# A change to a kernel

A Trainium2 kernel in raw Bass. Each change is traced through the code before it is run; then its result is given, and at the end why.

## The reference

~~~python
import numpy as np
import jax
import jax.numpy as jnp
def _softmax(x, axis=-1):
    return jax.nn.softmax(x, axis=axis)
def _gelu(x):
    return jax.nn.gelu(x, approximate=True)
def _silu(x):
    return jax.nn.silu(x)
def _sigmoid(x):
    return jax.nn.sigmoid(x)
def _layernorm(x, axis=-1, eps=1e-05):
    m = jnp.mean(x, axis=axis, keepdims=True)
    v = jnp.var(x, axis=axis, keepdims=True)
    return (x - m) / jnp.sqrt(v + eps)
def _scatter_add(tgt, idx, src, axis=0):
    return tgt.at[idx].add(src)
def _segment_sum(src, seg, n):
    return jax.ops.segment_sum(src, seg, n)
kernel_name = 'mk_seq_postln_d1_jaxref_r4_e7b352'
def setup_inputs(seed: int=0):
    np.random.seed(seed)
    _w = jnp.asarray
    def _L0_attn_setup():
        import jax, jax.numpy as jnp
        import numpy as np
        import math
        B, T, C = (64, 128, 256)
        LAYER_ID, N_LAYER = (6, 12)
        def _wkv(w, u, k, v):
            b, t, c = k.shape
            def step(carry, kv):
                aa, bb, pp = carry
                kt, vt = kv
                ww = u + kt
                q = jnp.maximum(pp, ww)
                e1 = jnp.exp(pp - q)
                e2 = jnp.exp(ww - q)
                y = (e1 * aa + e2 * vt) / (e1 * bb + e2)
                ww2 = pp + w
                q2 = jnp.maximum(ww2, kt)
                e1 = jnp.exp(ww2 - q2)
                e2 = jnp.exp(kt - q2)
                return ((e1 * aa + e2 * vt, e1 * bb + e2, q2), y)
            init = (jnp.zeros((b, c), k.dtype), jnp.zeros((b, c), k.dtype), jnp.full((b, c), -1e+38, k.dtype))
            _, ys = jax.lax.scan(step, init, (jnp.swapaxes(k, 0, 1), jnp.swapaxes(v, 0, 1)))
            return jnp.swapaxes(ys, 0, 1)
        key = jax.random.key(seed)
        k1, k2, k3, k4, k5 = jax.random.split(key, 5)
        r01 = LAYER_ID / N_LAYER
        r10 = 1.0 - r01
        i = jnp.arange(C, dtype=jnp.float32)
        ddd = i / C
        time_decay = -5.0 + 8.0 * (i / (C - 1)) ** (0.7 + 1.3 * r01)
        zigzag = ((jnp.arange(C) + 1) % 3 - 1).astype(jnp.float32) * 0.5
        time_first = jnp.full((C,), math.log(0.3), jnp.float32) + zigzag
        time_mix_k = (ddd ** r10).reshape(1, 1, C)
        time_mix_v = (ddd ** r10 + 0.3 * r01).reshape(1, 1, C)
        time_mix_r = (ddd ** (0.5 * r10)).reshape(1, 1, C)
        x = jax.random.normal(k1, (B, T, C), jnp.float32)
        Wk = jax.random.normal(k2, (C, C), jnp.float32) * 0.02
        Wv = jax.random.normal(k3, (C, C), jnp.float32) * 0.02
        Wr = jax.random.normal(k4, (C, C), jnp.float32) * 0.02
        Wo = jax.random.normal(k5, (C, C), jnp.float32) * 0.02
        return {'x': x, 'time_decay': time_decay, 'time_first': time_first, 'time_mix_k': time_mix_k, 'time_mix_v': time_mix_v, 'time_mix_r': time_mix_r, 'Wk': Wk, 'Wv': Wv, 'Wr': Wr, 'Wo': Wo}
    _L0_attn_in = _L0_attn_setup()
    def _L0_ffn_setup():
        import jax, jax.numpy as jnp
        import numpy as np
        DIM = 256
        HIDDEN = 768
        SCALE = 1.0 / 127.0
        def _dequant(w_int, dtype):
            return w_int.astype(dtype) * jnp.asarray(SCALE, dtype)
        key = jax.random.key(seed)
        k_x, k_g, k_u, k_d = jax.random.split(key, 4)
        x = jax.random.normal(k_x, (4, 512, DIM), dtype=jnp.float32)
        w_gate = jax.random.randint(k_g, (HIDDEN, DIM), -127, 128, dtype=jnp.int32)
        w_up = jax.random.randint(k_u, (HIDDEN, DIM), -127, 128, dtype=jnp.int32)
        w_down = jax.random.randint(k_d, (DIM, HIDDEN), -127, 128, dtype=jnp.int32)
        return {'x': x, 'w_gate': w_gate, 'w_up': w_up, 'w_down': w_down}
    _L0_ffn_in = _L0_ffn_setup()
    _d = {'L0_attn_x': _L0_attn_in['x'], 'L0_attn_time_decay': _L0_attn_in['time_decay'], 'L0_attn_time_first': _L0_attn_in['time_first'], 'L0_attn_time_mix_k': _L0_attn_in['time_mix_k'], 'L0_attn_time_mix_v': _L0_attn_in['time_mix_v'], 'L0_attn_time_mix_r': _L0_attn_in['time_mix_r'], 'L0_attn_Wk': _L0_attn_in['Wk'], 'L0_attn_Wv': _L0_attn_in['Wv'], 'L0_attn_Wr': _L0_attn_in['Wr'], 'L0_attn_Wo': _L0_attn_in['Wo'], 'L0_ffn_w_gate': _L0_ffn_in['w_gate'], 'L0_ffn_w_up': _L0_ffn_in['w_up'], 'L0_ffn_w_down': _L0_ffn_in['w_down']}
    _x0 = _d['L0_attn_x']
    _d['L0_attn_x'] = jax.random.normal(jax.random.fold_in(jax.random.key(seed), 1), (1, 4096, 256), dtype=_x0.dtype)
    del _x0
    return _d
def reference(L0_attn_x, L0_attn_time_decay, L0_attn_time_first, L0_attn_time_mix_k, L0_attn_time_mix_v, L0_attn_time_mix_r, L0_attn_Wk, L0_attn_Wv, L0_attn_Wr, L0_attn_Wo, L0_ffn_w_gate, L0_ffn_w_up, L0_ffn_w_down):
    def _L0_attn_ref(x, time_decay, time_first, time_mix_k, time_mix_v, time_mix_r, Wk, Wv, Wr, Wo):
        import jax, jax.numpy as jnp
        import numpy as np
        import math
        B, T, C = (64, 128, 256)
        LAYER_ID, N_LAYER = (6, 12)
        def _wkv(w, u, k, v):
            b, t, c = k.shape
            def step(carry, kv):
                aa, bb, pp = carry
                kt, vt = kv
                ww = u + kt
                q = jnp.maximum(pp, ww)
                e1 = jnp.exp(pp - q)
                e2 = jnp.exp(ww - q)
                y = (e1 * aa + e2 * vt) / (e1 * bb + e2)
                ww2 = pp + w
                q2 = jnp.maximum(ww2, kt)
                e1 = jnp.exp(ww2 - q2)
                e2 = jnp.exp(kt - q2)
                return ((e1 * aa + e2 * vt, e1 * bb + e2, q2), y)
            init = (jnp.zeros((b, c), k.dtype), jnp.zeros((b, c), k.dtype), jnp.full((b, c), -1e+38, k.dtype))
            _, ys = jax.lax.scan(step, init, (jnp.swapaxes(k, 0, 1), jnp.swapaxes(v, 0, 1)))
            return jnp.swapaxes(ys, 0, 1)
        xx = jnp.pad(x, ((0, 0), (1, 0), (0, 0)))[:, :-1]
        xk = x * time_mix_k + xx * (1.0 - time_mix_k)
        xv = x * time_mix_v + xx * (1.0 - time_mix_v)
        xr = x * time_mix_r + xx * (1.0 - time_mix_r)
        k = jnp.einsum('btc,dc->btd', xk, Wk)
        v = jnp.einsum('btc,dc->btd', xv, Wv)
        sr = jax.nn.sigmoid(jnp.einsum('btc,dc->btd', xr, Wr))
        w = -jnp.exp(time_decay)
        rwkv = sr * _wkv(w, time_first, k, v)
        return jnp.einsum('btc,dc->btd', rwkv, Wo)
    def _L0_ffn_ref(x, w_gate, w_up, w_down):
        import jax, jax.numpy as jnp
        import numpy as np
        DIM = 256
        HIDDEN = 768
        SCALE = 1.0 / 127.0
        def _dequant(w_int, dtype):
            return w_int.astype(dtype) * jnp.asarray(SCALE, dtype)
        wg = _dequant(w_gate, x.dtype)
        wu = _dequant(w_up, x.dtype)
        wd = _dequant(w_down, x.dtype)
        gate = jnp.einsum('bsd,hd->bsh', x, wg)
        up = jnp.einsum('bsd,hd->bsh', x, wu)
        h = jax.nn.silu(gate) * up
        return jnp.einsum('bsh,dh->bsd', h, wd)
    x = L0_attn_x
    x = _layernorm(x + _L0_attn_ref(x, L0_attn_time_decay, L0_attn_time_first, L0_attn_time_mix_k, L0_attn_time_mix_v, L0_attn_time_mix_r, L0_attn_Wk, L0_attn_Wv, L0_attn_Wr, L0_attn_Wo), axis=-1)
    x = _layernorm(x + _L0_ffn_ref(x, L0_ffn_w_gate, L0_ffn_w_up, L0_ffn_w_down), axis=-1)
    return x
_drawn_inputs = setup_inputs
def setup_inputs(seed=0):
    import zlib
    import numpy as np
    out = dict(_drawn_inputs(seed))
    spreads = {}
    factors = {'L0_attn_time_first': 8.0,
     'L0_attn_time_mix_k': 8.0,
     'L0_attn_time_mix_v': 5.546,
     'L0_attn_time_mix_r': 8.0,
     'L0_attn_Wk': 8.0,
     'L0_attn_Wr': 8.0}
    for name, (base, spread) in spreads.items():
        noise = np.random.default_rng([zlib.crc32(name.encode()), seed]).standard_normal(out[name].shape)
        drawn = base * np.exp(spread * noise) if base else spread * noise
        out[name] = jnp.asarray(drawn.astype(out[name].dtype))
    for name, factor in factors.items():
        out[name] = (out[name] * factor).astype(out[name].dtype)
    return out
~~~

## The kernel

This version passes the check below. Parts that the changes do not touch are left out, as marked.

~~~python
import concourse.bass as bass
from concourse import mybir
from contextlib import ExitStack
def rwkv_swiglu_kernel(nc: bass.Bass, xT: bass.AP, x: bass.AP, params: bass.AP, wk: bass.AP, wv: bass.AP,
                       wr: bass.AP, wo: bass.AP, wg: bass.AP, wu: bass.AP, wd: bass.AP, out: bass.AP):
    f32 = mybir.dt.float32
    f32r = mybir.dt.float32r
    i32 = mybir.dt.int32
    ALU = mybir.AluOpType
    ACT = mybir.ActivationFunctionType
    P = 128
    T, C = x.shape
    H = wd.shape[0]
    N = 512
    NC = T // N + 1
    CH = C // P
    NT = N // P
    NM = H // P
    NP = NM - 2
    NH = 3
    SCALE = 1.0 / 127.0
    EPS = 1e-5
    EXACT = 4096.0
    START = -1e38
    DECAY, FIRST, MIX = 0, 1, 2
    K, V, R = range(3)
    IN_NEW, IN_OLD, OUT_OLD, OUT_NEW = range(4)
    xT_v = xT.rearrange("(h p) t -> p h t", p=P)
    x_v = x.rearrange("(n p) c -> p n c", p=P)
    out_v = out.rearrange("(n p) c -> p n c", p=P)
    ctx = ExitStack()
    with ctx:
        def sb(name, shape, dt=f32):
            return ctx.enter_context(nc.sbuf_tensor(name, shape, dt))
        def ps(name, shape):
            return ctx.enter_context(nc.psum_tensor(name, shape, f32))
        def sem(name):
            return ctx.enter_context(nc.semaphore(name))
        xt = sb("xt", [P, CH, N + 1])
        xt0 = sb("xt0", [P, CH, N // 2 + 1])
        xrow = sb("xrow", [P, NT, C])
        par = sb("par", [P, 5, CH])
        decay = sb("decay", [P, CH])
        neg_decay = sb("neg_decay", [P, CH])
        eps = sb("eps", [P, 1])
        wkT = sb("wkT", [P, CH, C])
        wrT = sb("wrT", [P, CH, C])
        wvT = sb("wvT", [P, CH, C])
        woT = sb("woT", [P, CH, C])
        wg_i = sb("wg_i", [P, CH, H], i32)
        wu_i = sb("wu_i", [P, CH, H], i32)
# ... lines 52 to 64 left out
        ident = sb("ident", [P, P])
        dx = sb("dx", [P, CH, N])
        mix = sb("mix", [P, 3, CH, N])
        pmax = sb("pmax", [P, CH, N + 1])
        state = sb("state", [P, 2, CH, N + 1])
        gap = sb("gap", [P, CH, N])
        wts = sb("wts", [P, 4, CH, N])
        kv = sb("kv", [P, CH, N])
        num = sb("num", [P, CH, N])
        num2 = sb("num2", [P, CH, N])
        den = sb("den", [P, CH, N])
        recv = sb("recv", [P, CH, N])
        rwkv = sb("rwkv", [P, CH, N])
# ... lines 78 to 102 left out
        bank_a = ps("bank_a", [P, 2, N])
        bank_b = ps("bank_b", [P, 2, N])
        bank_c = ps("bank_c", [P, 2, N])
        bank_d = ps("bank_d", [P, 2, N])
# ... lines 107 to 116 left out
        xt0_in = sem("xt0_in")
        xt_in = sem("xt_in")
        xrow_in = sem("xrow_in")
        stored = sem("stored")
        decay_exp = sem("decay_exp")
        decay_ready = sem("decay_ready")
        consts_ready = sem("consts_ready")
        zeros_ready = sem("zeros_ready")
        ident_zero = sem("ident_zero")
        ident_ready = sem("ident_ready")
        state_zero = sem("state_zero")
        wg_ready = sem("wg_ready")
        wu_ready = sem("wu_ready")
# ... lines 130 to 146 left out
        k_ready = sem("k_ready")
# ... lines 148 to 151 left out
        gap_ready = sem("gap_ready")
        args_ready = sem("args_ready")
        wts_ready = sem("wts_ready")
        state_carried = sem("state_carried")
        bb_ready = sem("bb_ready")
        kv_ready = sem("kv_ready")
        aa_ready = sem("aa_ready")
        den_part = sem("den_part")
        den_ready = sem("den_ready")
        num_parts = sem("num_parts")
        num_ready = sem("num_ready")
        ln_ready = sem("ln_ready")
        rec_ready = sem("rec_ready")
        recv_ready = sem("recv_ready")
# ... lines 166 to 195 left out
        def first(c):
            return isinstance(c, int) and c == 0
        def last(c):
            return isinstance(c, int) and c == NC - 1
        def steps(c):
            return N // 2 if isinstance(c, int) and c in (0, NC - 1) else N
        def start(c):
            return 0 if first(c) else c * N - N // 2
        def x1_of(c):
            return x1_last if last(c) else x1
        def gate_bank(c):
            return bank_c if last(c) else bank_a
        def up_bank(c):
            return bank_d if last(c) else bank_b
        def halved(c):
            return N // steps(c)
        def share(c, i, h):
            return CH + 1 if isinstance(c, int) and (c, i, h) == (2, R, 0) else 1
        @block.sync
        def _(sp):
            def rows(c):
                return bass.ds(0 if first(c) else c * NT - NT // 2, steps(c) // P)
            def load_xt(c):
                if not (isinstance(c, int) and c == 1):
                    sp.wait_ge(mixed, (c - 1) * (3 * CH))
                sp.dma_start(xt[:, :, 0:steps(c) + 1],
                             xT_v[:, :, bass.ds(start(c), steps(c) + 1)]).then_inc(xt_in, 16)
            def load_xrow(c):
                if not first(c):
                    sp.wait_ge(res1_ready, c * 2)
                sp.dma_start(xrow[:, 0:steps(c) // P, :],
                             x_v[:, rows(c), :]).then_inc(xrow_in, 16)
            def store(c):
                sp.wait_ge(y_ready, c * NT + NT)
                sp.dma_start(out_v[:, rows(c), :], y[:, 0:steps(c) // P, :]).then_inc(stored, 16)
            def store_half(c, b):
                sp.wait_ge(y_ready, c * NT + 2 * b + 2)
                sp.dma_start(out_v[:, bass.ds(c * NT - NT // 2 + 2 * b, 2), :],
                             y[:, 2 * b:2 * b + 2, :]).then_inc(stored, 16)
            def store_last():
                c = NC - 1
                sp.wait_ge(y_last_ready, steps(c) // P)
                sp.dma_start(out_v[:, rows(c), :], y_last[:, :, :]).then_inc(stored, 16)
            sp.dma_start(xt0[:, :, :], xT_v[:, :, 0:steps(0) + 1]).then_inc(xt0_in, 16)
            sp.dma_start(wkT[:, :, :], wk.rearrange("(h p) d -> p h d", p=P)).then_inc(wk_in, 16)
            load_xt(1)
            sp.dma_start(wg_i[:, :, :], wg.rearrange("(h p) n -> p h n", p=P)).then_inc(wg_in, 16)
            sp.dma_start(wu_i[:, :, :], wu.rearrange("(h p) n -> p h n", p=P)).then_inc(wu_in, 16)
            sp.dma_start(wd_i[:, :, :], wd.rearrange("(m p) c -> p m c", p=P)).then_inc(wd_in, 16)
            sp.dma_start(woT[:, :, :], wo.rearrange("(h p) d -> p h d", p=P)).then_inc(wo_in, 16)
            load_xrow(0)
            load_xt(2)
            load_xrow(1)
            def loads_and_store(c):
                load_xt(c)
                load_xrow(c - 1)
                store(c - 3)
            loads_and_store(3)
            with sp.Fori(4, NC - 1) as c:
                loads_and_store(c)
            loads_and_store(NC - 1)
            load_xrow(NC - 1)
            store(NC - 3)
            store_half(NC - 2, 0)
            store_half(NC - 2, 1)
            store_last()
            sp.wait_ge(stored, 16 * (NC + 1))
        @block.gpsimd
        def _(pool):
            def diff(c, h):
                if h == 0:
                    pool.wait_ge(xt_in, c * 16)
                n = steps(c)
                nc.gpsimd.tensor_tensor(dx[:, h, 0:n], xt[:, h, 1:n + 1], xt[:, h, 0:n],
                                        ALU.subtract).then_inc(dx_ready, 1)
            def mixing(c, i, h):
                pool.wait_ge(dx_scaled, (c - 1) * (3 * CH) + (i * CH + h + 1))
                n = steps(c)
                nc.gpsimd.tensor_tensor(mix[:, i, h, 0:n], mix[:, i, h, 0:n], xt[:, h, 0:n],
                                        ALU.add).then_inc(mixed, share(c, i, h))
            def numerator(c, h):
                pool.wait_ge(num_parts, c * CH + (h + 1))
                n = steps(c)
                nc.gpsimd.tensor_tensor(num[:, h, 0:n], num[:, h, 0:n], num2[:, h, 0:n],
                                        ALU.add).then_inc(num_ready, 1)
            def low_part(c, m):
                pool.wait_ge(hhi_ready, c * NM + (m + 1))
                if not first(c):
                    pool.wait_ge(ffn_ready, c * 2)
                n = steps(c)
                nc.gpsimd.tensor_tensor(hlo[:, m, 0:n], hid[:, m % NH, 0:n], hhi[:, m, 0:n].bitcast(f32),
                                        ALU.subtract).then_inc(hlo_ready, 1)
            def mix_v2():
                pool.wait_ge(dx_scaled, 3 * CH)
                diff(2, 0)
                diff(2, 1)
                pool.wait_ge(v_ready, 2 * CH)
                for h in range(CH):
                    pool.wait_ge(dx_ready, CH + h + 1)
                    nc.gpsimd.tensor_scalar(mix[:, V, h, :], dx[:, h, :], par[:, MIX + V, h:h + 1], None,
                                            ALU.mult).then_inc(v2_scaled, 1)
                    pool.wait_ge(v2_scaled, h + 1)
                    nc.gpsimd.tensor_tensor(mix[:, V, h, :], mix[:, V, h, :], xt[:, h, 0:N],
                                            ALU.add).then_inc(v2_mixed, 1)
            def mix_chunk(c, which=range(3)):
                if not (isinstance(c, int) and c == 2):
                    diff(c, 0)
                    diff(c, 1)
                for i in which:
                    for h in range(CH):
                        mixing(c, i, h)
            def round_(j, ffn, nxt):
# ... lines 308 to 316 left out
                if nxt:
                    mix_chunk(j + 1, (K, R) if isinstance(j, int) and j == 1 else range(3))
            nc.gpsimd.memset(ident[:, :], 0.0).then_inc(ident_zero, 1)
            pool.wait_ge(ident_zero, 1)
            nc.gpsimd.affine_select(out=ident[:, :], in_=ident[:, :], compare_op=ALU.not_equal, fill=1.0, base=0,
                                    pattern=[[-1, P]], channel_multiplier=1).then_inc(ident_ready, 1)
            for h in range(CH):
                pool.wait_ge(r0_scaled, h + 1)
                nc.gpsimd.tensor_tensor(mix0[:, R, h, :], mix0[:, R, h, :], xt0[:, h, 0:steps(0)],
                                        ALU.add).then_inc(r0_mixed, 1)
            mix_chunk(1)
            pool.wait_ge(wd_in, 16)
            nc.gpsimd.tensor_copy(wd_r[:, :, :], wd_i[:, :, :]).then_inc(wd_ready, 1)
            mix_v2()
            pool.wait_ge(wide_ready, 1)
            any_wide = pool.value_load(wide[0:1, 0:1], min_val=0, max_val=1)
            with pool.If(any_wide == 1):
                pool.wait_ge(squares_ready, 6)
                pool.wait_ge(wg_ready, 1)
                pool.wait_ge(wu_ready, 1)
                for w_int, w_f32 in ((wg_i, wg_f), (wu_i, wu_f), (wd_i, wd_f)):
                    nc.gpsimd.tensor_copy(w_f32, w_int[:, :, :]).then_inc(ffn_w_f32_ready, 1)
            round_(1, True, True)
            round_(2, True, True)
            with pool.Fori(3, NC - 2) as j:
                round_(j, True, True)
            round_(NC - 2, True, True)
            round_(NC - 1, True, False)
            for m in range(NP):
                low_part(NC - 1, m)
        @block.scalar
        def _(sc):
            def weight(c, i, h):
                sc.wait_ge(args_ready, c * (4 * CH) + (h * 4 + i + 1))
                old = i in (IN_OLD, OUT_OLD)
                n = steps(c)
                nc.scalar.activation(wts[:, i, h, 0:n], wts[:, i, h, 0:n], ACT.Exp,
                                     scale=-1.0 if old else 1.0).then_inc(wts_ready, 1)
            def scale_dx(c, i, h):
                sc.wait_ge(dx_ready, (c - 1) * CH + (h + 1))
                if not (isinstance(c, int) and c == 1):
                    sc.wait_ge([k_ready, v_ready, r_ready][i], c * CH)
                n = steps(c)
                nc.scalar.activation(mix[:, i, h, 0:n], dx[:, h, 0:n], ACT.Copy,
                                     scale=par[:, MIX + i, h:h + 1]).then_inc(dx_scaled, share(c, i, h))
            def scale_chunk(c, which=range(3)):
                for i in which:
                    for h in range(CH):
                        scale_dx(c, i, h)
            def norm1(c):
# ... lines 367 to 371 left out
                for q in range(steps(c) // P):
                    nc.scalar.activation(x1_of(c)[:, q, :], res1[:, q, :], ACT.Identity, bias=shift1[:, q:q + 1],
                                         scale=rstd1[:, q:q + 1]).then_inc(x1_ready, halved(c))
            def norm2(c, rows):
                if 0 in rows:
# ... lines 377 to 379 left out
                for q in rows:
                    nc.scalar.activation(y[:, q, :], res2[:, q, :], ACT.Identity, bias=shift2[:, q:q + 1],
                                         scale=rstd2[:, q:q + 1]).then_inc(y_ready, halved(c))
            def log_den(c, h):
                sc.wait_ge(den_ready, c * CH + (h + 1))
                n = steps(c)
                nc.scalar.activation(den[:, h, 0:n], den[:, h, 0:n], ACT.Ln, scale=2.0).then_inc(ln_ready, 1)
            def reciprocal(c, h):
                sc.wait_ge(ln_ready, c * CH + (h + 1))
                n = steps(c)
                nc.scalar.activation(den[:, h, 0:n], den[:, h, 0:n], ACT.Exp, scale=-1.0).then_inc(rec_ready, 1)
            def receptance(c, h):
                sc.wait_ge(r_ready, c * CH + (h + 1))
                if not first(c):
                    sc.wait_ge(gated, c * CH)
                n = steps(c)
                nc.scalar.activation(recv[:, h, 0:n], bank_c[:, h, 0:n], ACT.Tanh, scale=0.5).then_inc(recv_ready, 1)
            def rstd(c, mv, lnv, rs, mv_ready, lnv_ready, rstd_ready):
                sc.wait_ge(mv_ready, c * NT + NT)
                nt = steps(c) // P
                nc.scalar.activation(lnv[:, 0:nt], mv[:, 0:nt, 1], ACT.Ln, bias=eps[:, 0:1]).then_inc(lnv_ready, 1)
                sc.wait_ge(lnv_ready, c + 1)
                nc.scalar.activation(rs[:, 0:nt], lnv[:, 0:nt], ACT.Exp, scale=-0.5).then_inc(rstd_ready, 1)
            def x1_high(c, h):
                sc.wait_ge(x1T_ready, c * CH + (h + 1))
                if not first(c):
                    sc.wait_ge(up_ready, c * NM)
                n = steps(c)
                nc.scalar.activation(x1hi[:, h, 0:n], bank_b[:, h, 0:n], ACT.Copy).then_inc(x1hi_ready, 1)
            def silu(c, m):
# ... lines 410 to 413 left out
                nc.scalar.activation(act[:, m % 2, 0:n], gate_bank(c)[:, m % 2, 0:n], ACT.Silu,
                                     scale=SCALE).then_inc(act_ready, 1)
            def hid_high(c, m):
                sc.wait_ge(hid_ready, c * NM + (m + 1))
                if not first(c):
                    sc.wait_ge(ffn_ready, c * 2)
                n = steps(c)
                nc.scalar.activation(hhi[:, m, 0:n], hid[:, m % NH, 0:n], ACT.Copy).then_inc(hhi_ready, 1)
# ... lines 422 to 448 left out
            def first_norm(j, nxt):
                rstd(j, mv1, lnv1, rstd1, mv1_ready, lnv1_ready, rstd1_ready)
                if first(j):
                    nc.scalar.activation(wu_r[:, :, :], wu_i[:, :, :], ACT.Copy).then_inc(wu_ready, 1)
                norm1(j)
                if not first(j) and not last(j):
                    rstd(j - 1, mv2, lnv2, rstd2, mv2_ready, lnv2_ready, rstd2_ready)
                if nxt and not first(j):
                    weights(j + 1, 0, range(2))
                x1_high(j, 0)
                x1_high(j, 1)
                if nxt and not first(j):
                    weights(j + 1, 0, range(2, 4))
                if nxt:
                    weights(j + 1, 1)
            def range_check():
                for n, (w_int, w_in, half) in enumerate(((wg_i, wg_in, 1), (wu_i, wu_in, 1), (wd_i, wd_in, NM // 2))):
                    sc.wait_ge(w_in, 16)
                    for i in range(2):
                        if n + i > 0:
                            sc.wait_ge(squares_ready, 2 * n + i)
                        w_half = w_int[:, i * half:(i + 1) * half, :].rearrange("p a b -> p (a b)")
                        nc.scalar.activation(y[:, :, :].rearrange("p a b -> p (a b)")[:, 0:H], w_half, ACT.Square,
                                             scale=1.0 / EXACT,
                                             accum_out=squares[:, 2 * n + i:2 * n + i + 1]).then_inc(squares_ready, 1)
            def weights(c, h, which=range(4)):
                for i in which:
                    weight(c, i, h)
            nc.scalar.dma_start(par[:, :, :], params).then_inc(par_in, 16)
            nc.scalar.dma_start(wvT[:, :, :], wv.rearrange("(h p) d -> p h d", p=P)).then_inc(wv_in, 16)
            nc.scalar.dma_start(wrT[:, :, :], wr.rearrange("(h p) d -> p h d", p=P)).then_inc(wr_in, 16)
            sc.preload_act_table_set("exp_and_others")
            sc.wait_ge(par_in, 16)
            nc.scalar.activation(decay[:, :], par[:, DECAY, :], ACT.Exp).then_inc(decay_exp, 1)
            for h in range(CH):
                sc.wait_ge(dx0_ready, h + 1)
                nc.scalar.activation(mix0[:, R, h, :], dx0[:, h, :], ACT.Copy,
                                     scale=par[:, MIX + R, h:h + 1]).then_inc(r0_scaled, 1)
            weights(0, 0)
            scale_chunk(1, [K])
# ... lines 489 to 520 left out
        def _(dve):
            def carry_max(c):
                if first(c):
                    return
                n = steps(c - 1)
                nc.vector.tensor_copy(pmax[:, :, 0:1], pmax[:, :, n:n + 1]).then_inc(pmax_carried, 1)
            def running_max(c, h):
                dve.wait_ge(k_ready, c * CH + (h + 1))
                if not first(c):
                    dve.wait_ge(pmax_carried, c)
                n = steps(c)
                nc.vector.tensor_tensor_scan(pmax[:, h, 1:n + 1], neg_decay[:, h:h + 1].broadcast_to([P, n]),
                                             bank_a[:, h, 0:n], pmax[:, h, 0:1], ALU.add,
                                             ALU.max).then_inc(pmax_ready, 1)
            def gaps(c, h):
                dve.wait_ge(pmax_ready, c * CH + (h + 1))
                n = steps(c)
                nc.vector.tensor_tensor(gap[:, h, 0:n], bank_a[:, h, 0:n], pmax[:, h, 0:n],
                                        ALU.subtract).then_inc(gap_ready, 1)
            def exp_args(c, h, which=range(4)):
                dve.wait_ge(gap_ready, c * CH + (h + 1))
                n = steps(c)
                for i in which:
                    s = decay[:, h:h + 1] if i in (IN_NEW, IN_OLD) else par[:, FIRST, h:h + 1]
                    op = ALU.max if i in (IN_OLD, OUT_OLD) else ALU.min
                    nc.vector.tensor_scalar(wts[:, i, h, 0:n], gap[:, h, 0:n], s, 0.0, ALU.add,
                                            op).then_inc(args_ready, 1)
            def weights_there(c, h):
                dve.wait_ge(wts_ready, c * (4 * CH) + (4 * h + 4))
            def carry_state(c):
                if first(c):
                    return
                n = steps(c - 1)
                nc.vector.tensor_copy(state[:, :, :, 0:1], state[:, :, :, n:n + 1]).then_inc(state_carried, 1)
            def scan_bb(c, h):
                weights_there(c, h)
                if not first(c):
                    dve.wait_ge(state_carried, c)
                n = steps(c)
                nc.vector.tensor_tensor_scan(state[:, 1, h, 1:n + 1], wts[:, IN_OLD, h, 0:n], wts[:, IN_NEW, h, 0:n],
                                             state[:, 1, h, 0:1], ALU.mult, ALU.add).then_inc(bb_ready, 1)
            def new_kv(c, h):
                dve.wait_ge(v_ready, c * CH + (h + 1))
                n = steps(c)
                nc.vector.tensor_tensor(kv[:, h, 0:n], wts[:, IN_NEW, h, 0:n], bank_d[:, h, 0:n],
                                        ALU.mult).then_inc(kv_ready, 1)
            def scan_aa(c, h):
                dve.wait_ge(kv_ready, c * CH + (h + 1))
                n = steps(c)
                nc.vector.tensor_tensor_scan(state[:, 0, h, 1:n + 1], wts[:, IN_OLD, h, 0:n], kv[:, h, 0:n],
                                             state[:, 0, h, 0:1], ALU.mult, ALU.add).then_inc(aa_ready, 1)
            def den_old(c, h):
                dve.wait_ge(bb_ready, c * CH + (h + 1))
                if not first(c):
                    dve.wait_ge(rwkv_ready, c * CH)
                n = steps(c)
                nc.vector.tensor_tensor(den[:, h, 0:n], wts[:, OUT_OLD, h, 0:n], state[:, 1, h, 0:n],
                                        ALU.mult).then_inc(den_part, 1)
            def den_sum(c, h):
                dve.wait_ge(den_part, c * CH + (h + 1))
                n = steps(c)
                nc.vector.tensor_tensor(den[:, h, 0:n], den[:, h, 0:n], wts[:, OUT_NEW, h, 0:n],
                                        ALU.add).then_inc(den_ready, 1)
            def num_old(c, h):
                dve.wait_ge(aa_ready, c * CH + (h + 1))
                n = steps(c)
                nc.vector.tensor_tensor(num[:, h, 0:n], wts[:, OUT_OLD, h, 0:n], state[:, 0, h, 0:n], ALU.mult)
            def num_new(c, h):
                n = steps(c)
                nc.vector.tensor_tensor(num2[:, h, 0:n], wts[:, OUT_NEW, h, 0:n], bank_d[:, h, 0:n],
                                        ALU.mult).then_inc(num_parts, 1)
            def numerator(c, h):
                dve.wait_ge(num_parts, c * CH + (h + 1))
                n = steps(c)
                nc.vector.tensor_tensor(num[:, h, 0:n], num[:, h, 0:n], num2[:, h, 0:n],
                                        ALU.add).then_inc(num_ready_dve, 1)
            def gate_num(c, h):
                if first(c):
                    dve.wait_ge(num_ready_dve, h + 1)
                elif last(c):
                    dve.wait_ge(num_ready_dve, CH + h + 1)
                else:
                    dve.wait_ge(num_ready, (c - 1) * CH + (h + 1))
                dve.wait_ge(recv_ready, c * CH + (h + 1))
                n = steps(c)
                nc.vector.scalar_tensor_tensor(out=num[:, h, 0:n], in0=recv[:, h, 0:n], scalar=1.0, in1=num[:, h, 0:n],
                                               op0=ALU.add, op1=ALU.mult).then_inc(gated, 1)
            def divide(c, h):
                dve.wait_ge(gated, c * CH + (h + 1))
# ... lines 610 to 613 left out
                nc.vector.tensor_tensor(rwkv[:, h, 0:n], num[:, h, 0:n], den[:, h, 0:n],
                                        ALU.mult).then_inc(rwkv_ready, 1)
            def row_stats(c, res, stats, res_ready, stats_ready, tiles=None):
                for q in tiles or range(steps(c) // P):
                    if q % 2 == 0:
                        dve.wait_ge(res_ready, c * 2 + halved(c) * (q // 2 + 1))
                    nc.vector.bn_stats(stats[:, q, :], res[:, q, :]).then_inc(stats_ready, halved(c))
            def mean_var(c, stats, mv, mv_ready):
                for q in range(steps(c) // P):
                    nc.vector.bn_aggr(mv[:, q, :], stats[:, q, :]).then_inc(mv_ready, halved(c))
            def residual1_stats(c):
# ... lines 625 to 627 left out
                for b in range(2 // halved(c)):
                    dve.wait_ge(attn_ready, c * 2 + halved(c) * (b + 1))
                    nc.vector.tensor_tensor(res1[:, 2 * b:2 * b + 2, :], attn[:, 2 * b:2 * b + 2, :],
                                            xrow[:, 2 * b:2 * b + 2, :], ALU.add).then_inc(res1_ready, halved(c))
                    row_stats(c, res1, stats1, res1_ready, stats1_ready, (2 * b, 2 * b + 1))
            def norm_rows(c, out, res, mv, rs, rstd_ready, ready, count):
                dve.wait_ge(rstd_ready, c + 1)
                for q in range(steps(c) // P):
                    nc.vector.tensor_scalar(out[:, q, :], res[:, q, :], mv[:, q, 0:1], rs[:, q:q + 1],
                                            ALU.subtract, ALU.mult).then_inc(ready, count)
            def shift_rows1(c):
                dve.wait_ge(rstd1_ready, c + 1)
                nt = steps(c) // P
                nc.vector.scalar_tensor_tensor(out=shift1[:, 0:nt], in0=mv1[:, 0:nt, 0], scalar=-1.0, in1=rstd1[:, 0:nt],
                                               op0=ALU.mult, op1=ALU.mult).then_inc(shift1_ready, 1)
            def x1_low(c, h):
                dve.wait_ge(x1hi_ready, c * CH + (h + 1))
                if not first(c):
                    dve.wait_ge(up_ready, c * NM)
                n = steps(c)
                nc.vector.tensor_tensor(x1lo[:, h, 0:n], bank_b[:, h, 0:n], x1hi[:, h, 0:n].bitcast(f32),
                                        ALU.subtract).then_inc(x1lo_ready, 1)
            def product(c, m):
# ... lines 651 to 657 left out
                nc.vector.tensor_tensor(hid[:, m % NH, 0:n], up_bank(c)[:, m % 2, 0:n], act[:, m % 2, 0:n],
                                        ALU.mult).then_inc(hid_ready, 1)
            def low_part(c, m):
                dve.wait_ge(hhi_ready, c * NM + (m + 1))
                if not first(c):
                    dve.wait_ge(ffn_ready, c * 2)
                n = steps(c)
                nc.vector.tensor_tensor(hlo[:, m, 0:n], hid[:, m % NH, 0:n], hhi[:, m, 0:n].bitcast(f32),
                                        ALU.subtract).then_inc(hlo_last_ready, 1)
            def residual2(c, banks=range(2)):
                if not first(c) and not last(c):
                    dve.wait_ge(y_ready, c * NT)
                for b in banks:
                    dve.wait_ge(ffn_ready, c * 2 + halved(c) * (b + 1))
                    nc.vector.scalar_tensor_tensor(out=(res2_last if last(c) else res2)[:, 2 * b:2 * b + 2, :], in0=ffn[:, 2 * b:2 * b + 2, :],
                                                   scalar=SCALE * SCALE, in1=x1_of(c)[:, 2 * b:2 * b + 2, :],
                                                   op0=ALU.mult, op1=ALU.add).then_inc(res2_ready, halved(c))
            def shift_rows2(c):
                dve.wait_ge(rstd2_ready, c + 1)
                nt = steps(c) // P
                nc.vector.scalar_tensor_tensor(out=shift2[:, 0:nt], in0=mv2[:, 0:nt, 0], scalar=-1.0, in1=rstd2[:, 0:nt],
                                               op0=ALU.mult, op1=ALU.mult).then_inc(shift2_ready, 1)
            def round_(j, ffn, nxt):
                def hidden(m):
                    if ffn:
                        product(j - 1, m)
                if not (isinstance(j, int) and j == 1):
                    begin_recurrence(j)
                scan_bb(j, 1)
                new_kv(j, 1)
                scan_aa(j, 0)
                hidden(0)
                scan_aa(j, 1)
                hidden(1)
                den_old(j, 0)
                den_old(j, 1)
                hidden(2)
                num_old(j, 0)
                num_old(j, 1)
                hidden(3)
                num_new(j, 0)
                num_new(j, 1)
                hidden(4)
                den_sum(j, 0)
                den_sum(j, 1)
                if first(j) or last(j):
                    numerator(j, 0)
                    numerator(j, 1)
                if last(j):
                    gate_num(j, 0)
                    gate_num(j, 1)
                    hidden(5)
# ... lines 710 to 730 left out
                    return
                if first(j):
                    next_max(1)
                    exp_args(1, 0)
                    norm_stats1(0)
                    range_flag()
                    exp_args(1, 1, [0, 1])
                    wide_flag()
                    exp_args(1, 1, [2])
                    norm_rows(0, x1, res1, mv1, rstd1, rstd1_ready, x1_ready, halved(0))
                    exp_args(1, 1, [3])
                    x1_low(0, 0)
                    x1_low(0, 1)
                    begin_recurrence(1)
                    return
                residual2(j - 1, range(2 // halved(j - 1)))
                row_stats(j - 1, res2, stats2, res2_ready, stats2_ready)
# ... lines 748 to 754 left out
                shift_rows1(j)
                running_max(j + 1, 1)
                gaps(j + 1, 0)
                gaps(j + 1, 1)
                exp_args(j + 1, 0)
                shift_rows2(j - 1)
                exp_args(j + 1, 1, (IN_NEW, IN_OLD))
                x1_low(j, 0)
                x1_low(j, 1)
                exp_args(j + 1, 1, (OUT_OLD, OUT_NEW))
            def range_flag():
                dve.wait_ge(squares_ready, 6)
                nc.vector.tensor_reduce(squares_max[:, :], squares[:, :], mybir.AxisListType.X,
                                        ALU.max).then_inc(squares_max_ready, 1)
                dve.wait_ge(squares_max_ready, 1)
                nc.vector.tensor_scalar(out_of_range[:, :], squares_max[:, :], 1.0, None,
                                        ALU.is_gt).then_inc(out_of_range_ready, 1)
            def wide_flag():
                dve.wait_ge(out_of_range_total, 1)
                nc.vector.tensor_scalar(wide[:, :], bank_b[0:1, 1, 0:1], 1.0, None, ALU.min).then_inc(wide_ready, 1)
            def begin_recurrence(c):
                carry_state(c)
                scan_bb(c, 0)
                new_kv(c, 0)
            def next_max(c):
                carry_max(c)
                running_max(c, 0)
                running_max(c, 1)
                gaps(c, 0)
                gaps(c, 1)
            def norm_stats1(c):
                residual1_stats(c)
                dve.wait_ge(stats1_ready, c * NT + NT)
                mean_var(c, stats1, mv1, mv1_ready)
            nc.vector.memset(eps[:, :], EPS)
            nc.vector.memset(zeros[:, :], 0.0).then_inc(zeros_ready, 1)
            nc.vector.memset(ones[:, :], 1.0)
            nc.vector.memset(pmax[:, :, 0:1], START)
            nc.vector.memset(state[:, :, :, 0:1], 0.0).then_inc(consts_ready, 1)
            def mix0_step(i, h):
                dve.wait_ge(dx0_ready, h + 1)
                nc.vector.scalar_tensor_tensor(out=mix0[:, i, h, :], in0=dx0[:, h, :],
                                               scalar=par[:, MIX + i, h:h + 1], in1=xt0[:, h, 0:steps(0)],
                                               op0=ALU.mult, op1=ALU.add).then_inc(kv0_mixed, 1)
            dve.wait_ge(xt0_in, 16)
            for h in range(CH):
# ... lines 801 to 803 left out
                    dve.wait_ge(par_in, 16)
                mix0_step(K, h)
            mix0_step(V, 0)
            mix0_step(V, 1)
            dve.wait_ge(decay_exp, 1)
            nc.vector.tensor_scalar(neg_decay[:, :], decay[:, :], -1.0, None, ALU.mult).then_inc(decay_ready, 1)
            dve.wait_ge(consts_ready, 1)
            dve.wait_ge(decay_ready, 1)
            for h in range(CH):
                running_max(0, h)
                gaps(0, h)
                exp_args(0, h)
            round_(0, False, True)
            round_(1, True, True)
            round_(2, True, True)
            with dve.Fori(3, NC - 2) as j:
# ... lines 820 to 838 left out
            def keep_warm(bank, times):
                for _ in range(times):
                    nc.tensor.matmul(bank[:, 0, 0:C], zeros[:, 0:P], zeros[:, :], start=True, stop=True)
# ... lines 842 to 1003 left out
def kernel(**inputs):
# ... lines 1005 to 1022 left out
    args = [nc.dram_tensor(k, v.shape, mybir.dt.from_np(v.dtype), kind="ExternalInput").ap()
            for k, v in arrays.items()]
    out = nc.dram_tensor("out", x.shape, mybir.dt.float32, kind="ExternalOutput").ap()
# ... lines 1026 to 1029 left out
~~~

## The check

Each version is built for the chip and then run in the instruction-level simulator with its race detector on. The run must end, and the outputs must be finite and agree with the reference within bounds. A version can fail by a data race, a semaphore race, a deadlock, NaN or inf, wrong values, a read of memory that it has not written, or a refusal by the build. The simulator fills memory that was never written with NaN and refuses most reads of bytes that still belong to an earlier tile.

## Change 1, to the kernel above

~~~diff
--- before.py
+++ after.py
@@ -21,10 +21,11 @@
     SCALE = 1.0 / 127.0
     EPS = 1e-5
     EXACT = 4096.0
-    START = -1e38
     DECAY, FIRST, MIX = 0, 1, 2
     K, V, R = range(3)
-    IN_NEW, IN_OLD, OUT_OLD, OUT_NEW = range(4)
+    IN_NEW, IN_OLD, OUT = range(3)
+    NW = 3
+    CAP = 2.0 ** 44
     xT_v = xT.rearrange("(h p) t -> p h t", p=P)
     x_v = x.rearrange("(n p) c -> p n c", p=P)
     out_v = out.rearrange("(n p) c -> p n c", p=P)
@@ -42,6 +43,7 @@
         par = sb("par", [P, 5, CH])
         decay = sb("decay", [P, CH])
         neg_decay = sb("neg_decay", [P, CH])
+        first_min = sb("first_min", [P, CH])
         eps = sb("eps", [P, 1])
         wkT = sb("wkT", [P, CH, C])
         wrT = sb("wrT", [P, CH, C])
@@ -68,7 +70,7 @@
         pmax = sb("pmax", [P, CH, N + 1])
         state = sb("state", [P, 2, CH, N + 1])
         gap = sb("gap", [P, CH, N])
-        wts = sb("wts", [P, 4, CH, N])
+        wts = sb("wts", [P, NW, CH, N])
         kv = sb("kv", [P, CH, N])
         num = sb("num", [P, CH, N])
         num2 = sb("num2", [P, CH, N])
@@ -120,6 +122,8 @@
         stored = sem("stored")
         decay_exp = sem("decay_exp")
         decay_ready = sem("decay_ready")
+        first_min_ready = sem("first_min_ready")
+        pmax_begun = sem("pmax_begun")
         consts_ready = sem("consts_ready")
         zeros_ready = sem("zeros_ready")
         ident_zero = sem("ident_zero")
@@ -156,7 +160,6 @@
         bb_ready = sem("bb_ready")
         kv_ready = sem("kv_ready")
         aa_ready = sem("aa_ready")
-        den_part = sem("den_part")
         den_ready = sem("den_ready")
         num_parts = sem("num_parts")
         num_ready = sem("num_ready")
@@ -274,9 +277,10 @@
                 nc.gpsimd.tensor_tensor(mix[:, i, h, 0:n], mix[:, i, h, 0:n], xt[:, h, 0:n],
                                         ALU.add).then_inc(mixed, share(c, i, h))
             def numerator(c, h):
+                pool.wait_ge(aa_ready, c * CH + (h + 1))
                 pool.wait_ge(num_parts, c * CH + (h + 1))
                 n = steps(c)
-                nc.gpsimd.tensor_tensor(num[:, h, 0:n], num[:, h, 0:n], num2[:, h, 0:n],
+                nc.gpsimd.tensor_tensor(num[:, h, 0:n], num2[:, h, 0:n], state[:, 0, h, 0:n],
                                         ALU.add).then_inc(num_ready, 1)
             def low_part(c, m):
                 pool.wait_ge(hhi_ready, c * NM + (m + 1))
@@ -346,12 +350,16 @@
                 low_part(NC - 1, m)
         @block.scalar
         def _(sc):
-            def weight(c, i, h):
-                sc.wait_ge(args_ready, c * (4 * CH) + (h * 4 + i + 1))
-                old = i in (IN_OLD, OUT_OLD)
+            def weight_out(c, h):
+                sc.wait_ge(gap_ready, c * CH + (h + 1))
+                n = steps(c)
+                nc.scalar.activation(wts[:, OUT, h, 0:n], gap[:, h, 0:n], ACT.Exp,
+                                     bias=par[:, FIRST, h:h + 1]).then_inc(wts_ready, 1)
+            def weight_in(c, i, h):
+                sc.wait_ge(args_ready, c * (2 * CH) + (h * 2 + i + 1))
                 n = steps(c)
                 nc.scalar.activation(wts[:, i, h, 0:n], wts[:, i, h, 0:n], ACT.Exp,
-                                     scale=-1.0 if old else 1.0).then_inc(wts_ready, 1)
+                                     scale=-1.0 if i == IN_OLD else 1.0).then_inc(wts_ready, 1)
             def scale_dx(c, i, h):
                 sc.wait_ge(dx_ready, (c - 1) * CH + (h + 1))
                 if not (isinstance(c, int) and c == 1):
@@ -454,11 +462,12 @@
                 if not first(j) and not last(j):
                     rstd(j - 1, mv2, lnv2, rstd2, mv2_ready, lnv2_ready, rstd2_ready)
                 if nxt and not first(j):
-                    weights(j + 1, 0, range(2))
+                    weight_out(j + 1, 0)
+                    weight_in(j + 1, IN_NEW, 0)
                 x1_high(j, 0)
                 x1_high(j, 1)
                 if nxt and not first(j):
-                    weights(j + 1, 0, range(2, 4))
+                    weight_in(j + 1, IN_OLD, 0)
                 if nxt:
                     weights(j + 1, 1)
             def range_check():
@@ -471,9 +480,10 @@
                         nc.scalar.activation(y[:, :, :].rearrange("p a b -> p (a b)")[:, 0:H], w_half, ACT.Square,
                                              scale=1.0 / EXACT,
                                              accum_out=squares[:, 2 * n + i:2 * n + i + 1]).then_inc(squares_ready, 1)
-            def weights(c, h, which=range(4)):
-                for i in which:
-                    weight(c, i, h)
+            def weights(c, h):
+                weight_out(c, h)
+                weight_in(c, IN_NEW, h)
+                weight_in(c, IN_OLD, h)
             nc.scalar.dma_start(par[:, :, :], params).then_inc(par_in, 16)
             nc.scalar.dma_start(wvT[:, :, :], wv.rearrange("(h p) d -> p h d", p=P)).then_inc(wv_in, 16)
             nc.scalar.dma_start(wrT[:, :, :], wr.rearrange("(h p) d -> p h d", p=P)).then_inc(wr_in, 16)
@@ -526,27 +536,31 @@
                 nc.vector.tensor_copy(pmax[:, :, 0:1], pmax[:, :, n:n + 1]).then_inc(pmax_carried, 1)
             def running_max(c, h):
                 dve.wait_ge(k_ready, c * CH + (h + 1))
-                if not first(c):
+                if first(c):
+                    dve.wait_ge(pmax_begun, h + 1)
+                else:
                     dve.wait_ge(pmax_carried, c)
                 n = steps(c)
                 nc.vector.tensor_tensor_scan(pmax[:, h, 1:n + 1], neg_decay[:, h:h + 1].broadcast_to([P, n]),
                                              bank_a[:, h, 0:n], pmax[:, h, 0:1], ALU.add,
                                              ALU.max).then_inc(pmax_ready, 1)
+            def begin_max(h):
+                dve.wait_ge(k_ready, h + 1)
+                nc.vector.tensor_tensor(pmax[:, h, 0:1], bank_a[:, h, 0:1], first_min[:, h:h + 1],
+                                        ALU.add).then_inc(pmax_begun, 1)
             def gaps(c, h):
                 dve.wait_ge(pmax_ready, c * CH + (h + 1))
                 n = steps(c)
                 nc.vector.tensor_tensor(gap[:, h, 0:n], bank_a[:, h, 0:n], pmax[:, h, 0:n],
                                         ALU.subtract).then_inc(gap_ready, 1)
-            def exp_args(c, h, which=range(4)):
+            def exp_args(c, h):
                 dve.wait_ge(gap_ready, c * CH + (h + 1))
                 n = steps(c)
-                for i in which:
-                    s = decay[:, h:h + 1] if i in (IN_NEW, IN_OLD) else par[:, FIRST, h:h + 1]
-                    op = ALU.max if i in (IN_OLD, OUT_OLD) else ALU.min
-                    nc.vector.tensor_scalar(wts[:, i, h, 0:n], gap[:, h, 0:n], s, 0.0, ALU.add,
-                                            op).then_inc(args_ready, 1)
+                for i in (IN_NEW, IN_OLD):
+                    nc.vector.tensor_scalar(wts[:, i, h, 0:n], gap[:, h, 0:n], decay[:, h:h + 1], 0.0, ALU.add,
+                                            ALU.max if i == IN_OLD else ALU.min).then_inc(args_ready, 1)
             def weights_there(c, h):
-                dve.wait_ge(wts_ready, c * (4 * CH) + (4 * h + 4))
+                dve.wait_ge(wts_ready, c * (NW * CH) + (NW * h + NW))
             def carry_state(c):
                 if first(c):
                     return
@@ -569,30 +583,22 @@
                 n = steps(c)
                 nc.vector.tensor_tensor_scan(state[:, 0, h, 1:n + 1], wts[:, IN_OLD, h, 0:n], kv[:, h, 0:n],
                                              state[:, 0, h, 0:1], ALU.mult, ALU.add).then_inc(aa_ready, 1)
-            def den_old(c, h):
+            def den_sum(c, h):
                 dve.wait_ge(bb_ready, c * CH + (h + 1))
                 if not first(c):
                     dve.wait_ge(rwkv_ready, c * CH)
                 n = steps(c)
-                nc.vector.tensor_tensor(den[:, h, 0:n], wts[:, OUT_OLD, h, 0:n], state[:, 1, h, 0:n],
-                                        ALU.mult).then_inc(den_part, 1)
-            def den_sum(c, h):
-                dve.wait_ge(den_part, c * CH + (h + 1))
-                n = steps(c)
-                nc.vector.tensor_tensor(den[:, h, 0:n], den[:, h, 0:n], wts[:, OUT_NEW, h, 0:n],
-                                        ALU.add).then_inc(den_ready, 1)
-            def num_old(c, h):
-                dve.wait_ge(aa_ready, c * CH + (h + 1))
-                n = steps(c)
-                nc.vector.tensor_tensor(num[:, h, 0:n], wts[:, OUT_OLD, h, 0:n], state[:, 0, h, 0:n], ALU.mult)
+                nc.vector.scalar_tensor_tensor(out=den[:, h, 0:n], in0=wts[:, OUT, h, 0:n], scalar=CAP,
+                                               in1=state[:, 1, h, 0:n], op0=ALU.min, op1=ALU.add).then_inc(den_ready, 1)
             def num_new(c, h):
                 n = steps(c)
-                nc.vector.tensor_tensor(num2[:, h, 0:n], wts[:, OUT_NEW, h, 0:n], bank_d[:, h, 0:n],
-                                        ALU.mult).then_inc(num_parts, 1)
+                nc.vector.scalar_tensor_tensor(out=num2[:, h, 0:n], in0=wts[:, OUT, h, 0:n], scalar=CAP,
+                                               in1=bank_d[:, h, 0:n], op0=ALU.min, op1=ALU.mult).then_inc(num_parts, 1)
             def numerator(c, h):
                 dve.wait_ge(num_parts, c * CH + (h + 1))
-                n = steps(c)
-                nc.vector.tensor_tensor(num[:, h, 0:n], num[:, h, 0:n], num2[:, h, 0:n],
+                dve.wait_ge(aa_ready, c * CH + (h + 1))
+                n = steps(c)
+                nc.vector.tensor_tensor(num[:, h, 0:n], num2[:, h, 0:n], state[:, 0, h, 0:n],
                                         ALU.add).then_inc(num_ready_dve, 1)
             def gate_num(c, h):
                 if first(c):
@@ -685,21 +691,17 @@
                     begin_recurrence(j)
                 scan_bb(j, 1)
                 new_kv(j, 1)
+                hidden(0)
                 scan_aa(j, 0)
-                hidden(0)
+                hidden(1)
                 scan_aa(j, 1)
-                hidden(1)
-                den_old(j, 0)
-                den_old(j, 1)
                 hidden(2)
-                num_old(j, 0)
-                num_old(j, 1)
-                hidden(3)
                 num_new(j, 0)
                 num_new(j, 1)
-                hidden(4)
+                hidden(3)
                 den_sum(j, 0)
                 den_sum(j, 1)
+                hidden(4)
                 if first(j) or last(j):
                     numerator(j, 0)
                     numerator(j, 1)
@@ -734,11 +736,9 @@
                     exp_args(1, 0)
                     norm_stats1(0)
                     range_flag()
-                    exp_args(1, 1, [0, 1])
+                    exp_args(1, 1)
                     wide_flag()
-                    exp_args(1, 1, [2])
                     norm_rows(0, x1, res1, mv1, rstd1, rstd1_ready, x1_ready, halved(0))
-                    exp_args(1, 1, [3])
                     x1_low(0, 0)
                     x1_low(0, 1)
                     begin_recurrence(1)
@@ -758,10 +758,9 @@
                 gaps(j + 1, 1)
                 exp_args(j + 1, 0)
                 shift_rows2(j - 1)
-                exp_args(j + 1, 1, (IN_NEW, IN_OLD))
+                exp_args(j + 1, 1)
                 x1_low(j, 0)
                 x1_low(j, 1)
-                exp_args(j + 1, 1, (OUT_OLD, OUT_NEW))
             def range_flag():
                 dve.wait_ge(squares_ready, 6)
                 nc.vector.tensor_reduce(squares_max[:, :], squares[:, :], mybir.AxisListType.X,
@@ -789,7 +788,6 @@
             nc.vector.memset(eps[:, :], EPS)
             nc.vector.memset(zeros[:, :], 0.0).then_inc(zeros_ready, 1)
             nc.vector.memset(ones[:, :], 1.0)
-            nc.vector.memset(pmax[:, :, 0:1], START)
             nc.vector.memset(state[:, :, :, 0:1], 0.0).then_inc(consts_ready, 1)
             def mix0_step(i, h):
                 dve.wait_ge(dx0_ready, h + 1)
@@ -807,9 +805,12 @@
             mix0_step(V, 1)
             dve.wait_ge(decay_exp, 1)
             nc.vector.tensor_scalar(neg_decay[:, :], decay[:, :], -1.0, None, ALU.mult).then_inc(decay_ready, 1)
+            nc.vector.tensor_scalar(first_min[:, :], par[:, FIRST, :], 0.0, None, ALU.min).then_inc(first_min_ready, 1)
             dve.wait_ge(consts_ready, 1)
             dve.wait_ge(decay_ready, 1)
+            dve.wait_ge(first_min_ready, 1)
             for h in range(CH):
+                begin_max(h)
                 running_max(0, h)
                 gaps(0, h)
                 exp_args(0, h)
~~~

### Trace

1. The diff in order.
   - Constants: `START` goes, `IN_NEW, IN_OLD, OUT = range(3)`, `NW = 3`, `CAP = 2.0 ** 44`.
   - Buffers: `first_min` [P, CH] is added and `wts` shrinks from 4 to 3 planes.
   - Semaphores: `first_min_ready` and `pmax_begun` are added, `den_part` goes.
   - Pool `numerator`: waits `aa_ready` too, and reads `num2` and `state[:, 0]`.
   - Scalar: `weight_out` reads `gap` with bias `par[:, FIRST]`; `weight_in` waits `args_ready` at 2 per half; `first_norm` and `weights` are reordered.
   - Vector: `begin_max` seeds `pmax`, `exp_args` makes two planes, `weights_there` counts 3, `den_sum`/`num_new` clip at `CAP`, `numerator` reads `state`, and `den_old`/`num_old` go.
   - Rounds: `hidden` calls shift; the `exp_args` calls merge; the `pmax` memset goes; `first_min` is computed before the startup loop.

2. Is the formula the same? The reference multiplies both old sums by exp(pp - q) and the new term by exp(u + k - q). Dividing numerator and denominator by exp(pp - q) leaves aa + E·v over bb + E, with E = exp(gap + u). `den_sum` forms min(E, CAP) + bb, and `num_new` plus `numerator` form min(E, CAP)·v + aa. The factor 2 in `log_den` still pairs with 1 + tanh. The algebra agrees.

3. First time step. `begin_max` gives pmax = k0 + min(u, 0), so gap = -min(u, 0) and E = exp(max(u, 0)) >= 1 with bb = 0: y = v0. The scan then gives max(k0 + min(u, 0) - decay, k0) = k0. `IN_NEW` is exp(min(gap + decay, 0)) = 1, and the state becomes (v0, 1), as in the reference. Later, bb holds a term of weight 1, so den >= 1.

4. Does the clip spoil values? It acts only for E > 2^44; the old sums there are smaller by about 2^-44 apart from a modest bb factor, below fp32 resolution. Ln sees about 2^45, near 31; its fp32 rounding costs a few 1e-6 relative. Values close.

5. Can E be inf? It needs gap + u > 88.7. With the factors, u is about -13.6, -9.6 or -5.6. k has a spread near 19, and pmax is at least the previous k. The few channels whose decay is 10 to 20 can approach a gap of 94. A rough estimate leaves this rare, though not excluded. The Trainium skill's page on ScalarE activation LUTs gives +Inf to +Inf for exp, but both readers of `OUT` apply `ALU.min` with `CAP` first, so an inf becomes 2^44 and no inf minus inf or 0 times inf follows. A small doubt remains if an intermediate inf itself counts.

6. Counts. Chunk c, half h: `exp_args` increments `args_ready` twice, `IN_NEW` then `IN_OLD`. For c = 0, h = 1, waits are 3 and 4; for c = 1, h = 0, they are 5 and 6; for c = 8, h = 1, they are 35 and 36. `wts_ready` rises three times per half: 3, 6 for chunk 0, 9 for chunk 1 half 0, and 54 at c = 8, h = 1. `weights_there` asks 6c + 3h + 3, the same numbers. In `first_norm` the order is out, new, old for half 0, then half 1; complete before the next half starts. Calls in the omitted scalar lines cannot be seen.

7. Is `gap` overwritten while ScalarE reads it? `gaps(c+1, h)` writes after `scan_bb(c, h)`, whose wait on `wts_ready` includes `weight_out(c, h)`. For c = 1, `begin_recurrence(1)` covers half 0 and `scan_bb(1, 1)` in round 1 covers half 1, both before `gaps(2, ...)`. Closed.

8. Is `wts[OUT]` overwritten too early? `weight_out(c+1, h)` waits `gap_ready`, incremented by an instruction behind `num_new(c)` and `den_sum(c)`. The Trainium skill's PSUM page says the VectorE queue is strict FIFO. `gate_num(c)` waits `num_ready`, which Pool gives after `num_parts`; `den_ready` reaches ScalarE, whose result `divide` needs. In chunks 0 and 8 `num_ready_dve` stands in. Closed for the printed part.

9. Pool now reads `state[:, 0, h, 0:n]`. The producer is ordered by `aa_ready` at 2c + h + 1, and column 0 is written by `carry_state(c)` before `scan_aa(c)`, with `state_carried` awaited in `scan_bb`. In reverse, `carry_state(c+1)` writes column 0 and `scan_aa(c+1)` the rest. For c = 1 to 7, `gate_num(c)` waits `num_ready` to (c-1)·2 + h + 1 on VectorE before round c+1 begins; its call in middle rounds lies in omitted lines, but `divide` waits `gated`, which only it increments. The copied column n is also ordered: `aa_ready` reached Pool and `num_ready` came back. For bb, `den_sum` waits `bb_ready`.

10. `num` is now first written by Pool for c. Could `divide(c-1)` still read it? Its `rwkv_ready` wait moved behind `num_new`, so the old protection through `den_old` is gone. However, `residual1_stats(c-1)` waits `attn_ready`, the attention product of `rwkv(c-1)`, before round c; `attention_out` is partly omitted, yet it has to consume `rwkv`. So `num_parts(c)` follows that completion. `num2(c)` is overwritten only after `gate_num(c-1)` saw Pool's or VectorE's addition finish. Closed, subject to that omitted producer.

11. `den_sum(c)` overwrites `den` after `rwkv_ready` at 2c. No partial value remains, so dropping `den_part` is consistent.

12. `begin_max` takes one PSUM input, `bank_a[:, h, 0:1]`, after `k_ready`, and one SBUF input; legal. `first_min` is awaited by `first_min_ready`, `par` by `par_in`. `running_max(0, h)` waits `pmax_begun` h + 1. Later `carry_max` writes column 0. No read of unwritten `pmax`. The clipped operations each have at most one PSUM input, `bank_d`. Pool's add has SBUF operands only.

13. Deadlock from the new order? `num_new` now precedes `hidden(3)`, and `den_sum` precedes `hidden(4)`, so those signals come sooner. `hidden(0)` and `hidden(1)` now precede `scan_aa`; the only new cross-engine wait for `aa_ready` is Pool's numerator, which already needed `num_parts`, behind `hidden(2)` still. In `round_(0)`, both arguments of half 1 come before `norm_rows`, while ScalarE takes them after `x1_high`. In a middle round `weight_out` needs only `gaps`, ahead of `shift_rows2`. No cycle among printed lines; `product`, `silu` and Pool's `round_` are partly omitted.

14. Forecast: pass. The riskiest new access is Pool's read of `state[:, 0, h, 0:n]`, closed by `pool.wait_ge(aa_ready, c * CH + (h + 1))` before it and `dve.wait_ge(num_ready, (c - 1) * CH + (h + 1))` after it. Remaining doubt lies with an overflowing exponential before the clip and the omitted lines.

Verdict before the run: it passes the check (chance of passing: 84 in 100).

### Result

The version produced NaN or inf.

~~~text
NonfiniteError: dt.float32@gap_set:[[1024, 128], [1, 256]]_acted has 127 nonfinite elements, 0.3875732421875%
~~~

## Trying a fix

Step 5 names the fault as a doubt: `weight_out` exponentiates `gap` plus `par[:, FIRST]` uncapped. The message's `gap` ... `_acted`, 128 partitions by 256 steps, is that output in a half-size chunk; 127 of 32768 elements are nonfinite before either reader's `CAP` applies. The argument needs the cap.

~~~diff
--- before.py
+++ after.py
@@ -27,4 +27,5 @@
     NW = 3
     CAP = 2.0 ** 44
+    ARG_CAP = 32.0
     xT_v = xT.rearrange("(h p) t -> p h t", p=P)
     x_v = x.rearrange("(n p) c -> p n c", p=P)
@@ -352,10 +353,9 @@
         def _(sc):
             def weight_out(c, h):
-                sc.wait_ge(gap_ready, c * CH + (h + 1))
-                n = steps(c)
-                nc.scalar.activation(wts[:, OUT, h, 0:n], gap[:, h, 0:n], ACT.Exp,
-                                     bias=par[:, FIRST, h:h + 1]).then_inc(wts_ready, 1)
+                sc.wait_ge(args_ready, c * (NW * CH) + (h * NW + 1))
+                n = steps(c)
+                nc.scalar.activation(wts[:, OUT, h, 0:n], wts[:, OUT, h, 0:n], ACT.Exp).then_inc(wts_ready, 1)
             def weight_in(c, i, h):
-                sc.wait_ge(args_ready, c * (2 * CH) + (h * 2 + i + 1))
+                sc.wait_ge(args_ready, c * (NW * CH) + (h * NW + i + 2))
                 n = steps(c)
                 nc.scalar.activation(wts[:, i, h, 0:n], wts[:, i, h, 0:n], ACT.Exp,
@@ -557,4 +557,6 @@
                 dve.wait_ge(gap_ready, c * CH + (h + 1))
                 n = steps(c)
+                nc.vector.tensor_scalar(wts[:, OUT, h, 0:n], gap[:, h, 0:n], par[:, FIRST, h:h + 1], ARG_CAP, ALU.add,
+                                        ALU.min).then_inc(args_ready, 1)
                 for i in (IN_NEW, IN_OLD):
                     nc.vector.tensor_scalar(wts[:, i, h, 0:n], gap[:, h, 0:n], decay[:, h:h + 1], 0.0, ALU.add,
~~~

The exponential's argument now ends at 32, so its result stays finite, while 32 exceeds the logarithm of `CAP` and leaves the later clips unchanged. `args_ready` rises three times per half in the order `OUT`, `IN_NEW`, `IN_OLD`, matching waits 1, 2 and 3. Overwriting `wts[:, OUT]` follows its VectorE readers. The remaining risks are omitted users of `args_ready` and a value error or second fault not reached before. Chance of passing: 84 in 100.

The patched version passed the check.

The run confirms that bounding the argument removes the overflow and that the new `args_ready` counts hold in the simulator; the patched version was not run on a chip. The patch cures the fault. It gives up the addition fused into Exp as a bias and the exponential taken straight from `gap`, for one more VectorE instruction per half. `ARG_CAP` lies above the logarithm of `CAP`, so the readers' minimum stays in effect.

## Why change 1 failed

The rule that decides comes from the check and the message: a non-finite value in an activation's output fails, even where a later minimum would hide it. Before the change, every Exp that makes a weight in `wts` took an argument clipped at 0, so no weight could exceed 1.

On a chip the later minimum would likely turn an inf into 2^44 and the output would stand, so likely only the checker objects. The Trainium skill gives exp(+Inf) as +Inf; the overflowing version was not run there.

The trace in hindsight. Step 5 found the right instruction, then reduced it to "a small doubt". It called an argument above 88.7 "rare, though not excluded" and argued that "both readers of `OUT` apply `ALU.min` with `CAP` first". That shows the output survives, not that the check does. The stated criterion lists NaN or inf as a failure and names no tolerated number.

The diff showed the gap: the removed `exp_args` clipped all four arguments, with `ALU.min` before scale 1 and `ALU.max` before scale -1. The change kept that for `IN_NEW` and `IN_OLD` and dropped it for `OUT` alone. The rarity was an estimate from spreads, not a bound, and the message counts 127 nonfinite elements in one output.

Step 4 weighed the clip only as a matter of accuracy and did not ask whether it came before or after the exponential. Step 14 repeated the doubt yet ranked a pass first. The patched version restores a clip before Exp, at 32 in place of 0, and keeps the rewritten formula.

To carry over. When a softmax-like rewrite moves a clip from the argument of Exp to its result, look for a proven upper bound on the argument. If only an estimate exists, an inf may arise, and this check refuses one that does even where a later minimum would hide it.
